# A change to a kernel

A Trainium2 kernel in raw Bass. Each change is traced through the code before it is run; then its result is given, and at the end why.

## The inputs

From the reference program:

~~~python
kernel_name = 'mk_conv_preact_d4_conv_nchw64_r2_4673d9'
~~~

The reference program's inputs, by name, type and shape:

~~~text
x: float32 [8, 32, 128, 128]
L0_conv_conv_w: float32 [32, 32, 3, 3]
L0_conv_conv_b: float32 [32]
L0_conv_bn_gamma: float32 [32]
L0_conv_bn_beta: float32 [32]
L0_conv_filt_x: float32 [1, 1, 3, 3]
L0_conv_filt_y: float32 [1, 1, 3, 3]
L1_conv_weight: float32 [32, 32, 3, 3]
L1_conv_bias: float32 [32]
L1_conv_op_w: float32 [81, 9]
L1_conv_op_b: float32 [81]
L2_conv_gate_w: float32 [1]
L2_conv_gate_b: float32 [1]
L3_conv_w1r: float32 [32, 32, 16, 16]
L3_conv_w1i: float32 [32, 32, 16, 16]
L3_conv_w2r: float32 [32, 32, 16, 16]
L3_conv_w2i: float32 [32, 32, 16, 16]
L3_conv_conv_w: float32 [32, 32, 3, 3]
L3_conv_conv_b: float32 [32]
~~~

## The kernel

This version passes the check below. Parts that the changes do not touch are left out, as marked.

~~~python
from contextlib import ExitStack
import concourse.bass as bass
from concourse import mybir
F32 = mybir.dt.float32
BF16 = mybir.dt.bfloat16
ALU = mybir.AluOpType
ACT = mybir.ActivationFunctionType
AX = mybir.AxisListType
B, C, H, W = 8, 32, 128, 128
P = 128
G = P // C
RB = H // G
PW = W + 2
CR = 4
CHUNKS = RB // CR
NPX = CR * W
TAPS = 9
STACKS = 3
COMBOS = 21
MODES = 16
KX = 2 * MODES
BIAS_ROWS = 3
PAIRS = [(0, 0), (1, 0), (2, 0), (0, 1), (1, 1), (0, 2)]
KROWS = BIAS_ROWS + TAPS * len(PAIRS)
GN_EPS = BN_EPS = 1e-5
MAG_EPS = 1e-6
START = 4
PR, PC = 3, 4
PIX = PR * PC
LANES = (PR + 2) * (PC + 2)
PHASES = PC + 2
NU = W // PC
HP = H + 1
ROWS = B * HP + 2
XROW = PHASES * NU * C
NROW = PHASES * NU
STEPS = TAPS * PIX
NV = 4
BLOCKS = -(-B * HP // (PR * 4 * NV))
FILL = 8
FILLS = -(-STEPS // FILL)
UG = 4
HALF_U = NU // 2
MAINS = 2 * NU // UG
FILL_AFTER = {0: (0,), 2: (1, 2), 3: (3,), 4: (4,), 5: (5,), 6: (6,), 7: (7,), 8: (8,), 10: (9, 10), 11: (11,), 12: (12,), 13: (13,)}
PIECES_D = (3, 7, 11, 15)
T2 = 2 * C
MIX_BANK = 4
QUAD = 4
QC = C // 4
XROWS = RB + 2
XSPAN = XROWS * PW
HALVES = 2
YPW = W + 4
CONST = {}
# ... lines 56 to 60 left out
NCONST = _at
def tap_pair(s, q):
    if s < 18:
        return (4 * (s // 9) + q, s % 9)
    k = 4 * (s - 18) + q
    return (8, k) if k < TAPS else None
def columns_of(m):
    return min(NV, (B * HP // PR - 4 * NV * m) // 4)
def first_row(m, q):
    return PR * (4 * NV * m + columns_of(m) * q)
def pieces(m):
    return [i for i in range(MAINS) if columns_of(m) == NV or i // 4 % 2 == 0]
def mains(m, i):
    return MAINS * m + len([n for n in pieces(m) if n < i])
def copies(m, i):
    by_d = len(PIECES_D) * m + len([n for n in pieces(m) if n < i and n in PIECES_D])
    return mains(m, i) - by_d, by_d
def piece_before(m, i, n):
    at = mains(m, i) - n
    m = min(at // MAINS, BLOCKS - 1)
    return m, pieces(m)[at - MAINS * m]
def fill_bank(f):
    return MIX_BANK + 2 * ((f + 1) % 2)
def fill_steps(f):
    return min(FILL, STEPS - FILL * f) // 2
class Ticks:
    def __init__(self, eng, sem):
        self.eng, self.sem, self.n = eng, sem, 0
    def inc(self, ins):
        ins.then_inc(self.sem, 1)
        self.n += 1
        return ins
    def wait(self):
        self.eng.wait_ge(self.sem, self.n)
def after(eng, sem, n):
    if n > 0:
        eng.wait_ge(sem, n)
def four_layers(nc, x, conv0_w, conv0_b, bn_gamma, bn_beta, filt_x, filt_y, conv1_w, mix1_w, conv1_b, op_rows,
                gate_w, gate_b, w1r, w1i, w2r, w2i, conv3_w, conv3_b, consts, out):
    def dram(name, shape, dt=F32):
        return nc.dram_tensor(name, shape, dt, kind="Internal")
# ... lines 102 to 111 left out
    def image_rows(t, b, n):
        return bass.AP(tensor=t, offset=(b * HP + 1) * n, ap=[[n, H], [1, n]])
    def separators(t, n):
        return bass.AP(tensor=t, offset=0, ap=[[HP * n, B + 1], [1, n]])
    def last_row(t, n):
        return bass.AP(tensor=t, offset=(ROWS - 1) * n, ap=[[n, 1], [1, n]])
    def image(t, b):
        return t[b].rearrange("c h w -> h c w")
    def layer1_image(b):
        return l1_dram.ap()[b * HP:b * HP + H]
    with ExitStack() as ctx:
        def sb(name, shape, dt=F32):
            return ctx.enter_context(nc.sbuf_tensor(name, shape, dt))
        def once(name):
            return ctx.enter_context(nc.semaphore(name))
        counted = []
        def sem(name):
            counted.append(once(name))
            return counted[-1]
        def two(name, make=once):
            return [make(name + "0"), make(name + "1")]
        arena = sb("arena", [P, 48300])
# ... lines 134 to 166 left out
        ps = ctx.enter_context(nc.psum_tensor("ps", [P, 8, NPX], F32))
        def part(at, n, rows=P):
            return arena[0:rows, at:at + n]
        def planes(at, width=W):
            return part(at, C * width).rearrange("p (c w) -> p c w", c=C)
        raw = [part(12288, 4096), part(16384, 4096)]
# ... lines 173 to 179 left out
        def phases(at):
            return part(at, XROW).rearrange("p (f u c) -> p f u c", f=PHASES, u=NU)
        xt = [planes(0), planes(22656)]
        yt = [planes(4096), planes(8192)]
        yp = [planes(12288, YPW), planes(26752, YPW)]
        xn1 = [phases(16512), phases(30976)]
        sqr = part(37120, 2048).rearrange("p (q u c) -> p q u c", q=2, u=NU)
        sq = part(39168, 2 * NPX).rearrange("p (a n) -> p a n", a=2)
        circ = part(40192, 8 * P).rearrange("p (a n) -> p a n", a=8)
        w_op = part(0, STEPS * T2).rearrange("p (s l) -> p s l", l=T2)
        ops = [part(at, STEPS * NV * NU) for at in (6912, 20736)]
        ysb = part(34560, 4 * HALF_U * STEPS).rearrange("p (t h u s) -> p t h u s", t=2, h=2, u=HALF_U)
        delta = part(41472, STEPS)
        norms = part(41580, 2 * 2 * NV * NU).rearrange("p (a t n) -> p a t n", a=2, t=2)
        w_mix = part(42092, TAPS * T2).rearrange("p (k o) -> p k o", o=T2)
        xs = part(42668, NV * HALF_U * T2).rearrange("p (e j u c) -> p e j u c", e=2, j=2, c=T2)
        stag = part(46764, NV * PR * W).rearrange("p (n a w) -> p n a w", n=NV, a=PR)
        xd = [planes(8192), planes(0), planes(4096)]
        ld = [planes(16384), planes(28996)]
        ld_first = planes(12288)
        xn3 = [planes(12288), planes(20480)]
        cpad = [part(24576 + XSPAN * n, XSPAN).rearrange("p (r w) -> p r w", w=PW) for n in range(2)]
        lo3 = part(33416, 2 * G * NPX).rearrange("p (a g n) -> p a g n", a=2, g=G)
        z = part(37512, C * 2 * KX).rearrange("p (c r x) -> p c r x", c=C, r=2)
        cs = part(39560, 2 * 2 * 4 * MODES * B).rearrange("p (r t x y b) -> p r t x y b", r=2, t=2, x=4, y=MODES)
        crossed = part(41608, 2 * NPX).rearrange("p (a n) -> p a n", a=2)
        wm = part(8192, 4 * C * 64).rearrange("p (t k m) -> p t k m", t=2, k=2 * C)
        ys = part(37512, 2048).rearrange("p (a b m) -> p a b m", a=8, b=B)
        v2 = part(8192, C * B * 2 * MODES, KX).rearrange("p (o b m) -> p o b m", o=C, b=B)
        v2b = part(31044, C * 2 * MODES, KX).rearrange("p (o m) -> p o m", o=C)
        u = part(28996, 2048).rearrange("p (m n) -> p m n", m=C // 2)
        xe = [planes(0), planes(20480), planes(24576)]
        le = [planes(4096), planes(16384), planes(32068)]
        def const(name, rows=P):
            a, b = CONST[name]
            return k[0:rows, a:b]
        dogm = const("dog").rearrange("p (a n) -> p a n", a=5)
        sobm = const("sobel").rearrange("p (a n) -> p a n", a=5)
        dftw = const("dft_w").rearrange("p (r n) -> p r n", r=2)
        idftw = const("idft_w")
        class Norm:
            def __init__(self, name, slot=0):
                self.slot = slot
                self.stats, self.mean, self.dev, self.var, self.shifted, self.root, self.out = (
                    once(f"{name}_{s}") for s in ("stats", "mean", "dev", "var", "shifted", "root", "out"))
                self.ready = once(f"{name}_ready") if name != "gn0" else None
        gn0, gn1, gn2, gn3 = Norm("gn0"), Norm("gn1"), Norm("gn2"), Norm("gn3", 2)
        const_loaded, shift_loaded, par_loaded, zero_ready, init_done, w0_loaded = (once(n) for n in (
            "const_loaded", "shift_loaded", "par_loaded", "zero_ready", "init_done", "w0_loaded"))
        zero_made, zero_stored, op_taken, op_placed, op_loaded, mix_loaded, delta_ready, ends_zero = (once(n) for n in (
            "zero_made", "zero_stored", "op_taken", "op_placed", "op_loaded", "mix_loaded", "delta_ready", "ends_zero"))
        step = once("step")
        conv0_mm, conv0_evac, conv0_stat = (once(n) for n in ("conv0_mm", "conv0_evac", "conv0_stat"))
        x_loaded, y_stored = two("x_loaded"), two("y_stored")
# ... lines 234 to 243 left out
        xd_loaded, x3_stored = ([once(f"{n}{i}") for i in range(3)] for n in ("xd_loaded", "x3_stored"))
        ld_loaded, l3_stored = two("ld_loaded"), two("l3_stored")
        x2_done, gray_mm, gray_done, dog_mm, dog_copy, sob_mm, sob_sq, mag_sum, mag_root, att_tanh, gain_done, att_mul, x3_done = (once(n) for n in (
            "x2_done", "gray_mm", "gray_done", "dog_mm", "dog_copy", "sob_mm", "sob_sq", "mag_sum", "mag_root", "att_tanh", "gain_done", "att_mul", "x3_done"))
        bands_ready, halo_ready, dfth_mm, dfth_copy, dftw_mm, dftw_copy, conv3_mm, conv3_evac = (once(n) for n in (
            "bands_ready", "halo_ready", "dfth_mm", "dfth_copy", "dftw_mm", "dftw_copy", "conv3_mm", "conv3_evac"))
        wm_loaded, spec_mm, spec_cross, spec_copy, spec_stored, spec_loaded = (once(n) for n in (
            "wm_loaded", "spec_mm", "spec_cross", "spec_copy", "spec_stored", "spec_loaded"))
        xe_loaded, le_loaded, out_stored = ([sem(f"{n}{i}") for i in range(3)] for n in ("xe_loaded", "le_loaded", "out_stored"))
        slice_done, idfth_mm, idfth_copy, idftw_mm, out_mul, out_done = (sem(n) for n in (
            "slice_done", "idfth_mm", "idfth_copy", "idftw_mm", "out_mul", "out_done"))
        def settle(eng):
            eng.nop(nofuse=True)
        block = ctx.enter_context(nc.Block())
        PARS = 8
        ZEROS = 5
        PLACED = TAPS * PR * 4
        def op_quads(m):
            n = columns_of(m) * NU
            return ops[m % 2][:, 0:STEPS * n].rearrange("p (g x s) -> p g x s", x=n, s=QUAD)
        def own_quads(m, f):
            return op_quads(m)[:, 2 * f:2 * f + -(-fill_steps(f) // 2), :, :]
        @block.sync
        def _(sp):
            def rows_in(tile, src, loaded):
                for h0 in (0, H // 2):
                    sp.dma_start(tile[h0:h0 + H // 2, :, :], src[h0:h0 + H // 2]).then_inc(loaded, 16)
            def x_in(b):
                own = x[b].rearrange("c (g r) w -> g c (r w)", g=G)
                rows = x[b].rearrange("c (g r) w -> g c r w", g=G)
                for g in range(G):
                    sp.dma_start(raw[b % 2][C * g:C * g + C, :], own[g]).then_inc(x_loaded[b % 2], 16)
                for g in range(1, G):
                    sp.dma_start(halo[C * g:C * g + C, b % 2, 0, :], rows[g - 1, :, RB - 1, :]).then_inc(x_loaded[b % 2], 16)
                    sp.dma_start(halo[C * g - C:C * g, b % 2, 1, :], rows[g, :, 0, :]).then_inc(x_loaded[b % 2], 16)
            def zeros_out():
                sp.wait_ge(zero_made, 1)
                sp.dma_start(separators(xcl, XROW), zero[0:B + 1, :]).then_inc(zero_stored, 16)
                sp.dma_start(last_row(xcl, XROW), zero[0:1, :]).then_inc(zero_stored, 16)
                sp.dma_start(separators(nimg, NROW), zero[0:B + 1, 0:NROW]).then_inc(zero_stored, 16)
                sp.dma_start(last_row(nimg, NROW), zero[0:1, 0:NROW]).then_inc(zero_stored, 16)
                sp.dma_start(w_dram.ap(), zero[:, 0:STEPS * C]).then_inc(zero_stored, 16)
            def operator_in():
                for j in range(TAPS):
                    cols = slice(18 * P, 18 * P + TAPS * C) if j == 8 else slice(TAPS * P * (j // 4), TAPS * P * (j // 4 + 1))
                    rows = op_rows[BIAS_ROWS - 1:BIAS_ROWS + TAPS, cols]
                    if j == 8:
                        own = rows.rearrange("r (k c) -> r k c", c=C)[:, :, 0:PC]
                    else:
                        own = rows.rearrange("r (k q c) -> r k q c", q=4, c=C)[:, :, j % 4, 0:PC]
                    sp.dma_start(op_dram.ap()[j], own).then_inc(op_taken, 16)
            def place_tap(j):
                dy, dx = divmod(j, 3)
                for a in range(PR):
                    col = PC * a * C + (PC + 2) * (a + dy) + dx
                    for my in range(3):
                        lane = (PC + 2) * (a + my)
                        dst = bass.AP(tensor=w_dram, offset=lane * STEPS * C + col, ap=[[PIX * C, 3 * TAPS], [STEPS * C + C + 1, PC]])
                        src = op_dram.ap()[j, 1 + 3 * my:4 + 3 * my].rearrange("r k b -> (r k) b")
                        sp.dma_start(dst, src, allow_slow_non_contiguous=True).then_inc(op_placed, 16)
                    dst = bass.AP(tensor=w_dram, offset=LANES * STEPS * C + col, ap=[[PIX * C, TAPS], [C + 1, PC]])
                    sp.dma_start(dst, op_dram.ap()[j, 0], allow_slow_non_contiguous=True).then_inc(op_placed, 16)
# ... lines 306 to 338 left out
            def norms_in(m):
                n = columns_of(m)
                for g in range(4):
                    for t in range(2):
                        rows = bass.AP(tensor=nimg, offset=first_row(m, 2 * t + g % 2) * NROW, ap=[[NU, LANES], [PR * NROW, n], [1, NU]])
                        dst = norms[C * g:C * g + LANES, m % 2, t, 0:n * NU].rearrange("p (n u) -> p n u", u=NU)
                        sp.dma_start(dst, rows).then_inc(norms_loaded[m % 2], 16)
            def pixels_in(m, half, e):
                for q in range(4):
                    for j in range(2):
                        src = bass.AP(tensor=xcl, offset=(first_row(m, q) + PR * (2 * e + j)) * XROW + HALF_U * C * half,
                                      ap=[[NU * C, LANES], [C, HALF_U], [1, C]])
                        dst = xs[C * q:C * q + LANES, e, j, :, C * (q % 2):C * (q % 2) + C]
                        sp.dma_start(dst, src).then_inc(xs_loaded[e], 16)
            def layer1_out(m):
                n = columns_of(m)
                for q in range(4):
                    dst = bass.AP(tensor=l1_dram, offset=first_row(m, q) * C * W, ap=[[W, C], [C * W, PR * n], [1, W]])
                    sp.dma_start(dst, stag[C * q:C * q + C, 0:n, :, :].rearrange("p n a w -> p (n a) w")).then_inc(l1_stored, 16)
# ... lines 358 to 396 left out
            def x1_in(t):
                sp.dma_start(xd[t % 3], x1_dram[t]).then_inc(xd_loaded[t % 3], 16)
            def l1_in(t):
                rows_in(ld_first if t == 0 else ld[t == 1], layer1_image(t), ld_loaded[t % 2])
# ... lines 401 to 423 left out
            sp.wait_ge(l1_stored, 64 * BLOCKS)
            def bands_out(t, half):
                bands = l3_dram[t].rearrange("c (g e j r) w -> e j c g (r w)", g=G, e=HALVES, j=4)
                sp.wait_ge(conv3_evac, 2 * t + half + 1)
                for j in range(4):
                    sp.dma_start(bands[half, j], lo3[C * j:C * j + C, half, :, :]).then_inc(l3_stored[half], 16)
            sp.wait_ge(x2_done, 4)
            l1_in(2)
            def weights_in():
                sp.wait_ge(x3_stored[(B - 2) % 3], 16 * ((B - 2) // 3 + 1))
                sp.wait_ge(bands_ready, B - 1)
                sp.wait_ge(dfth_mm, 4 * (B - 1))
                for r, t, w in ((0, 0, w1r), (1, 0, w1i), (0, 1, w2r), (1, 1, w2i)):
                    for q in range(4):
                        sp.dma_start(wm[C * q:C * q + C, t, C * r:C * r + C, :],
                                     w[:, :, 4 * q:4 * q + 4, :].rearrange("i o x y -> i o (x y)")).then_inc(wm_loaded, 16)
            def x3_in(b):
                sp.dma_start(xe[b % 3], x3_dram[b]).then_inc(xe_loaded[b % 3], 16)
            def l3_in(b):
                rows_in(le[b % 3], image(l3_dram, b), le_loaded[b % 3])
            for t in range(B):
                if t == B - 1:
# ... lines 446 to 448 left out
                if t >= 2:
                    bands_out(t - 2, 1)
                if t + 3 < B:
                    sp.wait_ge(x2_done, 4 * (t + 3))
# ... lines 453 to 457 left out
                if t >= 1:
                    bands_out(t - 1, 0)
            for half in range(2):
                sp.wait_ge(l3_stored[half], 64 * (B - 2))
            sp.wait_ge(x3_stored[(B - 3) % 3], 16 * ((B - 3) // 3 + 1))
            l3_in(0)
            l3_in(1)
            sp.wait_ge(gn3.out, 4 * B)
            sp.wait_ge(x3_stored[(B - 1) % 3], 16 * ((B - 1) // 3 + 1))
            x3_in(0)
            sp.wait_ge(bands_ready, B)
            sp.wait_ge(dfth_mm, 4 * B)
            x3_in(1)
            bands_out(B - 2, 1)
            sp.wait_ge(conv3_mm, 2 * (B - 1))
            x3_in(2)
            for t in range(2):
                sp.wait_ge(spec_copy, 2 * t + 2)
                for q in range(4):
                    first = MODES * t + 4 * q
                    sp.dma_start(spec_dram[first:first + 4].rearrange("x o m -> o x m"),
                                 ys[C * q:C * q + C, 4 * t:4 * t + 4, :, :].rearrange("p x b m -> p x (b m)")).then_inc(spec_stored, 16)
            sp.wait_ge(spec_stored, 16 * 8)
            sp.dma_start(arena[0:KX, 8192:8192 + C * B * 2 * MODES], spec_dram.rearrange("x o m -> x (o m)")).then_inc(spec_loaded, 16)
            for half in range(HALVES):
                bands_out(B - 1, half)
            for half in range(2):
                sp.wait_ge(l3_stored[half], 64 * B)
            l3_in(2)
            for b in range(B):
                sp.wait_ge(out_done, START + 8 * (b + 1))
                sp.dma_start(image(out, b), xe[b % 3]).then_inc(out_stored[b % 3], 16)
                if b + 3 < B:
                    l3_in(b + 3)
                if 1 <= b and b + 2 < B:
                    sp.wait_ge(out_stored[(b - 1) % 3], START + 16 * ((b - 1) // 3 + 1))
                    x3_in(b + 2)
            for b in range(B - 3, B):
                sp.wait_ge(out_stored[b % 3], START + 16 * (b // 3 + 1))
        @block.tensor
        def _(pe):
            def group_means(gn, n):
                pe.wait_ge(gn.stats, n + 1)
                after(pe, gn.shifted, n)
                for half, e in enumerate((1, 4)):
                    m = pe.matmul(ps[:, 4, 0:C], const("mean"), st[:, :, e], start=half == 0, stop=half == 1)
                m.then_inc(gn.mean, 1)
            def group_vars(gn, n):
                pe.wait_ge(gn.dev, n + 1)
                for half in range(2):
                    m = pe.matmul(ps[:, 4, 0:C], const("var"), dev[:, :, half], start=half == 0, stop=half == 1)
                m.then_inc(gn.var, 1)
            def conv(weights, tile, half, bank, taps=range(TAPS)):
                for tap in taps:
                    dy, dx = divmod(tap, 3)
                    for j in range(4):
                        r = 4 * CR * half + CR * j + dy
                        for g in range(G):
                            m = pe.matmul(ps[C * j:C * j + C, bank + g, :], weights[C * g:C * g + C, dy, dx, :],
                                          tile[C * g:C * g + C, r:r + CR, dx:dx + W], start=tap == 0, stop=tap == TAPS - 1)
                return m
# ... lines 519 to 521 left out
            def image_means(b):
                pe.wait_ge(gn0.stats, b + 1)
                after(pe, conv0_evac, 2 * (b - 1))
                pe.matmul(ps[:, 4, 0:1], const("same_o"), agg0[:, 0:1], start=True, stop=True).then_inc(gn0.mean, 1)
                pe.wait_ge(gn0.dev, b + 1)
                pe.matmul(ps[:, 5, 0:1], const("same_o"), col0[:, 2:3], start=True, stop=True).then_inc(gn0.var, 1)
            def conv0(b, half):
                pe.wait_ge(gn0.out, b + 1)
                after(pe, conv0_evac, 2 * b + half - 1)
                conv(w_conv0, xpad[b % 2], half, 4 * half).then_inc(conv0_mm, 1)
# ... lines 532 to 543 left out
            def filter5(h, n):
                pe.wait_ge(relu_done, 4 * h + n // 2 + 1)
                after(pe, c5_used, 8 * h + n - 1)
                for d in range(5):
                    m = pe.matmul(ps[:, n % 2, :], circ[:, d, :], yp[h % 2][:, 4 * n:4 * n + 4, 4 - d:4 - d + W], start=d == 0, stop=d == 4)
                m.then_inc(c5_mm, 1)
            def filter3(h, n):
                after(pe, c3_sq, 8 * h + n - 1)
                for d in range(3):
                    m = pe.matmul(ps[:, 2 + n % 2, :], circ[:, 5 + d, :], yp[h % 2][:, 4 * n:4 * n + 4, 4 - d:4 - d + W], start=d == 0, stop=d == 2)
                m.then_inc(c3_mm, 1)
# ... lines 555 to 631 left out
            def blur(t):
                pe.wait_ge(gray_done, t + 1)
                for d in range(5):
                    m = pe.matmul(ps[:, 5, W:2 * W], dogm[:, d, :], gray[:, d:d + W], start=d == 0, stop=d == 4)
                m.then_inc(dog_mm, 1)
            def sobel(t):
                pe.wait_ge(dog_copy, t + 1)
                for n, d in enumerate((0, 2)):
                    m = pe.matmul(ps[:, 5, 2 * W:3 * W], sobm[:, n, :], dog[:, d:d + W], start=n == 0, stop=n == 1)
                for d in range(3):
                    m = pe.matmul(ps[:, 5, 3 * W:4 * W], sobm[:, 2 + d, :], dog[:, d:d + W], start=d == 0, stop=d == 2)
                m.then_inc(sob_mm, 1)
            def dft_rows(t, n):
                pe.wait_ge(gn3.out, 4 * t + n + 1)
                after(pe, dfth_copy, 4 * t + n - 1)
                for c in range(QC * n, QC * n + QC):
                    at = 2 * KX * (c % QC)
                    m = pe.matmul(ps[:, 6 + n % 2, at:at + 2 * KX], xn3[t % 2][:, c, :], const("dft_h"), start=True, stop=True)
                m.then_inc(dfth_mm, 1)
            def dft_columns(t):
                pe.wait_ge(dfth_copy, 4 * (t + 1))
                after(pe, dftw_copy, 2 * t)
                for half in range(2):
                    for xx in range(4):
                        for q in range(4):
                            for r in range(2):
                                at = 256 + (4 * half + xx) * 2 * MODES
                                m = pe.matmul(ps[C * q:C * q + C, 4, at:at + 2 * MODES], z[:, :, r, MODES * half + 4 * q + xx],
                                              dftw[:, r, :], start=r == 0, stop=r == 1)
                m.then_inc(dftw_mm, 1)
            def gray_sum(t, n):
                pe.wait_ge(gn2.out, 4 * t + n + 1)
                if n == 0:
                    after(pe, sob_sq, t)
                for c in range(QC * n, QC * n + QC):
                    m = pe.matmul(ps[:, 5, 0:W], ident[:, :], xn3[t % 2][:, c, :], start=c == 0, stop=c == C - 1)
                if n == 3:
                    m.then_inc(gray_mm, 1)
            def conv3(t, half, taps):
                if taps[0] == 0:
                    if half == 0:
                        pe.wait_ge(halo_ready, t + 1)
                    after(pe, conv3_evac, 2 * t + half)
                m = conv(w_conv3, cpad[t % 2], half, 0, taps)
                if taps[-1] == TAPS - 1:
                    m.then_inc(conv3_mm, 1)
# ... lines 678 to 682 left out
            TAP_PARTS = ((0, 1, 2), (3, 4, 5), (6, 7, 8))
            for t in range(-2, B + 1):
                for n in range(4):
                    if t >= 2 and n < 2:
                        conv3(t - 2, 1, TAP_PARTS[n + 1])
                    if 0 <= t + 1 < B:
                        gray_sum(t + 1, n)
# ... lines 690 to 698 left out
                for n in range(4):
                    if 1 <= t < B and n < 3:
                        conv3(t - 1, 0, TAP_PARTS[n])
                    if 0 <= t < B:
                        dft_rows(t, n)
# ... lines 704 to 708 left out
                if 0 <= t < B:
                    if t + 2 < B:
                        pe.wait_ge(gn2.shifted, t + 3)
                    dft_columns(t)
                if 1 <= t < B:
                    conv3(t - 1, 1, TAP_PARTS[0])
            def mix_spectrum():
                for grp in range(4):
                    for m_ in range(KX):
                        x8, ky = 2 * grp + m_ // MODES, m_ % MODES
                        t, xx = divmod(x8, 4)
                        for q in range(4):
                            rows, at = slice(C * q, C * q + C), 2 * C * (q % 2)
                            m = pe.matmul(ps[at:at + 2 * C, 4 * (q // 2) + grp, 16 * m_:16 * m_ + 16], wm[rows, t, :, xx * MODES + ky],
                                          cs[rows, :, t, xx, ky, :], start=True, stop=True)
                    m.then_inc(spec_mm, 1)
            pe.wait_ge(wm_loaded, 16 * 16)
            pe.wait_ge(dftw_copy, 2 * B)
            pe.wait_ge(conv3_evac, 2 * (B - 1))
            mix_spectrum()
            pe.wait_ge(spec_copy, 4)
            for half in range(HALVES):
                conv3(B - 1, half, range(TAPS))
            pe.wait_ge(conv3_evac, 2 * B)
            with pe.Fori(0, B) as b:
                pe.wait_ge(slice_done, START + b + 1)
                for half in range(2):
                    if half == 0:
                        pe.wait_ge(idfth_copy, START + 2 * b)
                    settle(pe)
                    for j in range(8 * half, 8 * half + 8):
                        for q in range(4):
                            c, s = 2 * j + q // 2, q % 2
                            m = pe.matmul(ps[C * q:C * q + C, j // 4, H * (j % 4):H * (j % 4) + H], v2b[:, c, :],
                                          const("idft_h", KX)[:, H * s:H * s + H], start=True, stop=True)
                    m.then_inc(idfth_mm, 1)
                for half in range(2):
                    pe.wait_ge(idfth_copy, START + 2 * b + half + 1)
                    for q in range(4):
                        pe.wait_ge(out_mul, START + 8 * b + 4 * half + q - 3)
                        for c in range(16 * half + q, 16 * half + 16, 4):
                            rows, at = slice(2 * C * (c % 2), 2 * C * (c % 2) + 2 * C), W * (c % 16 // 4)
                            m = pe.matmul(ps[:, 4 + q, at:at + W], u[rows, c // 2, :], idftw[rows, :], start=True, stop=True)
                        m.then_inc(idftw_mm, 1)
        @block.scalar
        def _(act):
            for q in range(G):
                for dx in range(3):
                    act.dma_start(w_conv0[C * q:C * q + C, :, dx, :], conv0_w[C * dx:C * dx + C, :, :]).then_inc(w0_loaded, 16)
            act.wait_ge(const_loaded, 32)
            act.wait_ge(init_done, 1)
            def band_out(image, tile, half, stored):
                bands = image.rearrange("c (g e j r) w -> e j c g (r w)", g=G, e=HALVES, j=4)
                for j in range(4):
                    act.dma_start(bands[half, j], tile[C * j:C * j + C, half, :, :]).then_inc(stored[half], 16)
            for b in range(B):
                for half in range(HALVES):
                    act.wait_ge(conv0_mm, 2 * b + half + 1)
                    after(act, y_stored[half], 64 * b)
                    after(act, conv0_stat, 2 * b + half - 1)
                    for n in range(2):
                        m = nc.scalar.activation(ylo[:, half, 2 * n:2 * n + 2, :].rearrange("p g n -> p (g n)"),
                                                 ps[:, 4 * half + 2 * n:4 * half + 2 * n + 2, :].rearrange("p a n -> p (a n)"),
                                                 ACT.Identity, bias=bias[:, 0:1])
                    m.then_inc(conv0_evac, 1)
                    act.wait_ge(conv0_evac, 2 * b + half + 1)
                    band_out(y_dram[b], ylo, half, y_stored)
            def group_root(gn, n):
                act.wait_ge(gn.shifted, n + 1)
                nc.scalar.activation(root[:, :], sd[:, :], ACT.Sqrt).then_inc(gn.root, 1)
            def normalise(gn, n, q, tile, src):
                act.wait_ge(gn.ready, n + 1)
                for c in range(QC * q, QC * q + QC):
                    m = nc.scalar.activation(tile[:, c], src[:, c], ACT.Identity,
                                             scale=rstd[:, gn.slot + n % 2, c:c + 1], bias=nmr[:, gn.slot + n % 2, c:c + 1])
                m.then_inc(gn.out, 1)
            def relu(h, q):
                if q == 0:
                    act.wait_ge(yt_loaded[h % 2], 32 * (h // 2 + 1))
                    after(act, c3_mm, 8 * (h - 1))
                for c in range(QC * q, QC * q + QC):
                    m = nc.scalar.activation(yp[h % 2][:, c, 4:YPW], yt[h % 2][:, c, :], ACT.Relu, scale=bn_a[:, c:c + 1], bias=bn_b[:, c:c + 1])
                m.then_inc(relu_main, 1)
                act.wait_ge(relu_main, 4 * h + q + 1)
                tile = yp[h % 2][:, QC * q:QC * q + QC, :]
                nc.scalar.copy(tile[:, :, 0:4], tile[:, :, W:YPW]).then_inc(relu_done, 1)
            def gradient(h, n):
                act.wait_ge(c3_mm, 8 * h + n + 1)
                after(act, c3_used, 8 * h + n - 1)
                nc.scalar.activation(sq[:, n % 2, :], ps[:, 2 + n % 2, :], ACT.Square).then_inc(c3_sq, 1)
            def squares(h, q):
                if q == 0:
                    act.wait_ge(gn1.out, 4 * (h + 1))
                after(act, norm_sum, 4 * h + q - 1)
                nc.scalar.activation(sqr[:, q % 2, :, :], xn1[h % 2][:, 1 + q, :, :], ACT.Square).then_inc(norm_sq, 1)
            def norm_roots(h):
                act.wait_ge(norm_sum, 4 * (h + 1))
                after(act, norm_stored[(h - 1) % 2], 16 * ((h - 1) // 2 + 1))
                if h == 0:
                    act.wait_ge(ends_zero, 1)
                own = r2[:, :].rearrange("p (q u) -> p q u", q=PC)
                nc.scalar.activation(rn6[:, 1:1 + PC, :], own, ACT.Sqrt)
                nc.scalar.activation(rn6[:, 0, 1:NU], own[:, PC - 1, 0:NU - 1], ACT.Sqrt)
                nc.scalar.activation(rn6[:, PHASES - 1, 0:NU - 1], own[:, 0, 1:NU], ACT.Sqrt).then_inc(norm_root, 1)
            def by_phase(par):
                return xn1[par][:, 1:1 + PC, :, :].rearrange("p f u c -> p c u f")
            def by_column(tile):
                return tile.rearrange("p c (u f) -> p c u f", f=PC)
# ... lines 817 to 838 left out
            def tanh_out(m, f):
                n, sub = columns_of(m) * NU, fill_steps(f)
                act.wait_ge(fill_mm, FILLS * m + f + 1)
                after(act, main_mm, MAINS * (m - 1))
                raw_op = ps[:, fill_bank(f):fill_bank(f) + 2, 0:sub * n]
                own = own_quads(m, f)
                if sub == QUAD:
                    own = own.rearrange("p g x s -> p g (x s)")
                else:
                    own = own[:, 0].rearrange("p x (a s) -> p a x s", a=2)
                    raw_op = raw_op.rearrange("p a (x s) -> p a x s", s=sub)
                nc.scalar.activation(own, raw_op, ACT.Tanh).then_inc(fill_tanh, 1)
            def products_out(m, i):
                e, bank = i // 4 % 2, 2 * (mains(m, i) % 2)
                act.wait_ge(main_mm, mains(m, i) + 1)
                after(act, mix_mm, 2 * m + 2 * i // MAINS)
                u = UG * (i % 4)
                nc.scalar.copy(ysb[:, :, e, u:u + UG, :].rearrange("p t u s -> p t (u s)"), ps[:, bank:bank + 2, 0:UG * STEPS]).then_inc(main_out_a, 1)
            for f in range(FILLS):
                tanh_out(0, f)
# ... lines 859 to 870 left out
            def dft_out(t, n):
                act.wait_ge(dfth_mm, 4 * t + n + 1)
                if n == 0:
                    after(act, dftw_mm, t)
                nc.scalar.copy(z[:, QC * n:QC * n + QC, :, :].rearrange("p c r x -> p (c r x)"), ps[:, 6 + n % 2, :]).then_inc(dfth_copy, 1)
            def spectrum(t):
                act.wait_ge(dftw_mm, t + 1)
                sp_ = ps[:, 4, 256:256 + 8 * 2 * MODES].rearrange("p (x r y) -> p r x y", x=8, r=2)
                for r in range(2):
                    nc.scalar.activation(cs[:, r, :, :, :, t:t + 1].rearrange("p t x y b -> p (t x) (y b)"),
                                         sp_[:, r, :, :], ACT.Copy).then_inc(dftw_copy, 1)
            def conv3_out(t, half):
                act.wait_ge(conv3_mm, 2 * t + half + 1)
                after(act, l3_stored[half], 64 * t)
                for n in range(2):
                    m = nc.scalar.activation(lo3[:, half, 2 * n:2 * n + 2, :].rearrange("p g n -> p (g n)"),
                                             ps[:, 2 * n:2 * n + 2, :].rearrange("p a n -> p (a n)"),
                                             ACT.Identity, bias=bias[:, 2:3])
                m.then_inc(conv3_evac, 1)
            for t in range(-2, B + 1):
                if 0 <= t + 1 < B:
# ... lines 892 to 895 left out
                    act.wait_ge(gray_mm, t + 2)
                    nc.scalar.copy(gray[:, 2:W + 2], ps[:, 5, 0:W]).then_inc(gray_done, 1)
                if t >= 2:
                    conv3_out(t - 2, 1)
                if 0 <= t + 1 < B:
                    act.wait_ge(dog_mm, t + 2)
                    nc.scalar.copy(dog[:, 1:W + 1], ps[:, 5, W:2 * W]).then_inc(dog_copy, 1)
                    act.wait_ge(sob_mm, t + 2)
                    after(act, gain_done, t + 1)
# ... lines 905 to 915 left out
                            dft_out(t, q - 2)
                if 0 <= t + 1 < B:
                    act.wait_ge(mag_root, t + 2)
                    nc.scalar.activation(r2[:, :], rn[:, :], ACT.Tanh, scale=gate_h[:, 0:1], bias=gate_h[:, 1:2]).then_inc(att_tanh, 1)
                if 0 <= t < B:
                    dft_out(t, 2)
                if t + 2 < B:
                    group_root(gn2, t + 2)
                if 0 <= t < B:
                    dft_out(t, 3)
                if 1 <= t < B:
                    conv3_out(t - 1, 0)
                if 0 <= t < B:
                    spectrum(t)
            for grp in range(4):
                act.wait_ge(spec_mm, grp + 1)
                after(act, spec_copy, grp - 1)
                for q in range(4):
                    at = 2 * C * (q % 2) + C
                    m = nc.scalar.copy(crossed[C * q:C * q + C, grp % 2, :], ps[at:at + C, 4 * (q // 2) + grp, :])
                m.then_inc(spec_cross, 1)
            for half in range(HALVES):
                conv3_out(B - 1, half)
            act.wait_ge(spec_loaded, 16)
            with act.Fori(0, B) as b:
                act.wait_ge(idfth_mm, START + 2 * b)
                nc.scalar.copy(v2b, v2[:, :, bass.ds(b, 1), :].rearrange("p o b m -> p (o b) m")).then_inc(slice_done, 1)
                for half in range(2):
                    act.wait_ge(idfth_mm, START + 2 * b + half + 1)
                    act.wait_ge(idftw_mm, START + 8 * b)
                    for n in range(2):
                        m = nc.scalar.copy(u[:, 8 * half + 4 * n:8 * half + 4 * n + 4, :].rearrange("p a n -> p (a n)"), ps[:, 2 * half + n, :])
                    m.then_inc(idfth_copy, 1)
        @block.gpsimd
        def _(pool):
            for s in counted:
                pool.sem_inc(s, START)
            nc.gpsimd.memset(powers[:, :], -0.5)
            nc.gpsimd.memset(bsm[:, 6:7], 0.0).then_inc(init_done, 1)
            pool.wait_ge(init_done, 1)
            nc.gpsimd.memset(zero, 0.0).then_inc(zero_made, 1)
            nc.gpsimd.memset(w_mix, 0.0)
            nc.gpsimd.memset(xs, 0.0).then_inc(tiles_zero, 1)
            for b in range(B):
                pool.wait_ge(gn0.shifted, b + 1)
                nc.gpsimd.tensor_tensor(col0[:, 3:4], col0[:, 3:4], powers[:, 0:1], ALU.pow).then_inc(gn0.root, 1)
            pool.wait_ge(gn0.shifted, B + 1)
            nc.gpsimd.tensor_tensor(root[:, :], sd[:, :], powers[:, :], ALU.pow).then_inc(gn0.root, 1)
            for h in range(B):
                pool.wait_ge(gn1.out, 4 * (h + 1))
                tile = xn1[h % 2]
                nc.gpsimd.tensor_copy(tile[:, 0, 1:NU, :], tile[:, PC, 0:NU - 1, :])
                nc.gpsimd.tensor_copy(tile[:, PHASES - 1, 0:NU - 1, :], tile[:, 1, 1:NU, :]).then_inc(edge_done, 1)
                if h == B - 2:
                    pool.wait_ge(x1_stored[0], 16 * (B // 2))
                    nc.gpsimd.memset(w_op, 0.0).then_inc(op_zero, 1)
            def quarter(tile, q):
                return tile[:, QC * q:QC * q + QC, :]
            def tail_sum(i):
                tile, l1 = xd[i % 3], ld_first if i == 0 else ld[i == 1]
                pool.wait_ge(xd_loaded[i % 3], 16 * (i // 3 + 1))
                pool.wait_ge(ld_loaded[i % 2], 32 * (i // 2 + 1))
                for q in range(4):
                    nc.gpsimd.tensor_tensor(quarter(tile, q), quarter(tile, q), quarter(l1, q), ALU.add).then_inc(x2_done, 1)
            tail_sum(0)
            tail_sum(1)
            for t in range(B):
                after(pool, halo_ready, t)
                if t + 2 < B:
                    tail_sum(t + 2)
                    pool.wait_ge(x2_done, 4 * (t + 3))
                tile = cpad[t % 2]
                pool.wait_ge(bands_ready, t + 1)
                for g in range(G):
                    above, own, below = (slice(C * (n % G), C * (n % G) + C) for n in (g - 1, g, g + 1))
                    nc.gpsimd.tensor_copy(tile[own, 0, :], tile[above, RB, :])
                    m = nc.gpsimd.tensor_copy(tile[own, XROWS - 1, :], tile[below, 1, :])
                m.then_inc(halo_ready, 1)
        @block.vector
        def _(dve):
            def quarter(tile, q):
                return tile[:, QC * q:QC * q + QC, :]
            def group_stats(tile, c0, n):
                for c in range(c0, c0 + n):
                    m = nc.vector.bn_stats(st[:, c, :], tile[:, c, :])
                return m
# ... lines 1002 to 1014 left out
            def group_shift(gn, n):
                dve.wait_ge(gn.var, n + 1)
                nc.vector.tensor_scalar(sd[:, :], ps[:, 4, 0:C], GN_EPS, None, ALU.add).then_inc(gn.shifted, 1)
            def group_scale(gn, n, t):
                dve.wait_ge(gn.root, n + 1)
                t.inc(nc.vector.reciprocal(rstd[:, gn.slot + n % 2, :], root[:, :]))
                t.wait()
                nc.vector.scalar_tensor_tensor(out=nmr[:, gn.slot + n % 2, :], in0=mu[:, :], scalar=-1.0, in1=rstd[:, gn.slot + n % 2, :],
                                               op0=ALU.mult, op1=ALU.mult).then_inc(gn.ready, 1)
# ... lines 1024 to 1057 left out
            def image_stats(b):
                for half in range(HALVES):
                    dve.wait_ge(conv0_evac, 2 * b + half + 1)
                    for g in range(G):
                        m = nc.vector.bn_stats(bst[:, (HALVES * b + half) * G + g, :], ylo[:, half, g, :])
                    m.then_inc(conv0_stat, 1)
            def operator_parts():
                nc.vector.memset(norms, 1.0)
                eye = const("eye_o")
                for tap in range(TAPS):
                    dy, dx = divmod(tap, 3)
                    for a in range(PR):
                        at, lane = PIX * tap + PC * a, (PC + 2) * (a + dy) + dx
                        m = nc.vector.tensor_copy(delta[:, at:at + PC], eye[:, lane:lane + PC])
                m.then_inc(delta_ready, 1)
                dve.wait_ge(par_loaded, 16 * PARS)
                nc.vector.tensor_scalar(gate_h[:, :], gate[:, :], 0.5, None, ALU.mult)
# ... lines 1075 to 1087 left out
            def circulants(taps):
                dve.wait_ge(shift_loaded, 16 * (2 + 3 * G))
                for d in taps:
                    for a in range(5 if d < 5 else 3):
                        s = f5[:, a, d:d + 1] if d < 5 else f3[:, 3 * a + d - 5:3 * a + d - 4]
                        if a == 0:
                            t.inc(nc.vector.tensor_scalar(circ[:, d, :], shift[:, a, :], s, None, ALU.mult))
                        else:
                            t.inc(nc.vector.scalar_tensor_tensor(out=circ[:, d, :], in0=shift[:, a, :], scalar=s, in1=circ[:, d, :],
                                                                 op0=ALU.mult, op1=ALU.add))
                        t.wait()
            image_norm(0)
            for b in range(B):
# ... lines 1101 to 1107 left out
                if b in (4, 5, 6, 7):
                    circulants((2 * b - 8, 2 * b - 7))
            dve.wait_ge(conv0_stat, B * HALVES)
            nc.vector.bn_aggr(bagg[:, :], bst[:, :, :].rearrange("p a s -> p (a s)")).then_inc(bn_dev, 1)
            dve.wait_ge(bn_mat, 1)
# ... lines 1113 to 1142 left out
            def curvature(h, n):
# ... lines 1144 to 1146 left out
                dve.wait_ge(c5_mm, 8 * h + n + 1)
                nc.vector.tensor_tensor(own, own, ps[:, n % 2, :], ALU.add).then_inc(c5_used, 1)
                dve.wait_ge(c3_sq, 8 * h + n + 1)
                dve.wait_ge(c5_used, 8 * h + n + 1)
                nc.vector.tensor_tensor(own, own, sq[:, n % 2, :], ALU.add).then_inc(c3_used, 1)
                dve.wait_ge(c3_used, 8 * h + n + 1)
                m = group_stats(xt[h % 2], 4 * n, 4)
                if n == 7:
                    m.then_inc(gn1.stats, 1)
            def half_norm(h):
                dve.wait_ge(gn1.ready, h + 1)
                dve.wait_ge(xn1_stored[h % 2], 16 * (h // 2))
                for q in (2, 3):
                    for c in range(QC * q, QC * q + QC):
                        m = nc.vector.tensor_scalar(xn1[h % 2][:, 1:1 + PC, :, c].rearrange("p f u -> p u f"),
                                                    xt[h % 2][:, c, :].rearrange("p (u f) -> p u f", f=PC), rstd[:, gn1.slot + h % 2, c:c + 1],
                                                    nmr[:, gn1.slot + h % 2, c:c + 1], ALU.mult, ALU.add)
                    m.then_inc(gn1.out, 1)
            def channel_sums(h, q):
                dve.wait_ge(norm_sq, 4 * h + q + 1)
                nc.vector.tensor_reduce(r2[:, NU * q:NU * q + NU], sqr[:, q % 2, :, :], AX.X, ALU.add).then_inc(norm_sum, 1)
# ... lines 1168 to 1181 left out
            def add_delta(m, f):
                n, steps = columns_of(m) * NU, 2 * fill_steps(f)
                own = own_quads(m, f)
                d = delta[:, FILL * f:FILL * f + steps].rearrange("p (g x s) -> p g x s", x=1, s=QUAD).to_broadcast([P, steps // QUAD, n, QUAD])
                dve.wait_ge(fill_tanh, FILLS * m + f + 1)
                nc.vector.tensor_tensor(own, own, d, ALU.add).then_inc(op_done, 1)
            def mixed_out(m, half):
                n = columns_of(m)
                dve.wait_ge(mix_mm, 2 * m + half + 1)
                if half == 0:
                    after(dve, l1_stored, 64 * m)
                cols = W // 2
                for v in range(n):
                    at = HALF_U * PIX * (v // 2)
                    own = stag[:, v, :, cols * half:cols * half + cols].rearrange("p a (u b) -> p u a b", b=PC)
                    mixed = ps[:, MIX_BANK + v % 2, at:at + HALF_U * PIX].rearrange("p (u a b) -> p u a b", a=PR, b=PC)
                    done = nc.vector.tensor_scalar(own, mixed, bias[:, 1:2], None, ALU.add)
                done.then_inc(mix_out, 1)
            def products_out(m, i):
                e, bank = i // 4 % 2, 2 * (mains(m, i) % 2)
                dve.wait_ge(main_mm, mains(m, i) + 1)
                after(dve, mix_mm, 2 * m + 2 * i // MAINS)
                u = UG * (i % 4)
                nc.vector.tensor_copy(ysb[:, :, e, u:u + UG, :].rearrange("p t u s -> p t (u s)"), ps[:, bank:bank + 2, 0:UG * STEPS]).then_inc(main_out_d, 1)
# ... lines 1206 to 1219 left out
            def tail_stats(i):
                for q in range(4):
                    dve.wait_ge(x2_done, 4 * i + q + 1)
                    m = group_stats(xd[i % 3], QC * q, QC)
                m.then_inc(gn2.stats, 1)
# ... lines 1225 to 1237 left out
            def magnitude(i):
                dve.wait_ge(sob_sq, i + 1)
                after(dve, att_mul, 4 * i)
                nc.vector.scalar_tensor_tensor(out=ra[:, :], in0=r2[:, :], scalar=MAG_EPS, in1=rn[:, :], op0=ALU.add, op1=ALU.add).then_inc(mag_sum, 1)
            def attention(i):
                dve.wait_ge(att_tanh, i + 1)
                nc.vector.tensor_scalar(ra[:, :], r2[:, :], 0.5, 1.5, ALU.mult, ALU.add).then_inc(gain_done, 1)
            def bands(i):
                rows = xn3[i % 2].rearrange("p c w -> p w c")
                out_ = cpad[i % 2][:, 1:RB + 1, :].rearrange("p r w -> p w r")
                after(dve, conv3_mm, 2 * (i - 1))
                dve.wait_ge(gn3.out, 4 * (i + 1))
                nc.vector.transpose(out_[:, 1:W + 1, :], rows)
                nc.vector.transpose(out_[:, 0:1, :], rows[:, W - 1:W, :])
                nc.vector.transpose(out_[:, PW - 1:PW, :], rows[:, 0:1, :]).then_inc(bands_ready, 1)
# ... lines 1253 to 1284 left out
            for b in range(B):
                x3, l3 = xe[b % 3], le[b % 3]
                dve.wait_ge(xe_loaded[b % 3], START + 16 * (b // 3 + 1))
                dve.wait_ge(le_loaded[b % 3], START + 32 * (b // 3 + 1))
                for half in range(2):
                    for q in range(4):
                        dve.wait_ge(idftw_mm, START + 8 * b + 4 * half + q + 1)
                        def pick(tile):
                            return tile[:, 16 * half:16 * half + 16, :].rearrange("p (n q) w -> p n q w", q=4)[:, :, q, :]
                        g = ps[:, 4 + q, :].rearrange("p (n w) -> p n w", n=4)
                        nc.vector.tensor_tensor(pick(l3), pick(l3), g, ALU.mult).then_inc(out_mul, 1)
                        dve.wait_ge(out_mul, START + 8 * b + 4 * half + q + 1)
                        nc.vector.tensor_tensor(pick(x3), pick(x3), pick(l3), ALU.add).then_inc(out_done, 1)
def _by_column(w_oikk):
    import numpy as np
    return np.transpose(w_oikk, (3, 1, 2, 0)).reshape(3 * C, 3, C)
def _stacked(w_oikk):
    import numpy as np
    w = np.transpose(w_oikk.reshape(C, C, TAPS), (2, 1, 0))
    r = np.zeros((4, C, STACKS, C), w.dtype)
    for j in range(TAPS):
        r[j % 4, :, j // 4, :] = w[j]
    return r.reshape(P, STACKS, C)
def _constants():
    import numpy as np
    k = np.zeros((P, NCONST + 5 * P), np.float64)
    def put(name, a):
        lo, hi = CONST[name]
        k[:a.shape[0], lo:hi] = a
# ... lines 1314 to 1336 left out
    put("idft_w", np.tile(np.concatenate([cw, -sw, -sw, -cw], 0), (2, 1)))
# ... lines 1338 to 1340 left out
def kernel(**inputs):
# ... lines 1342 to 1358 left out
    tile4 = lambda a: np.tile(a.reshape(C, 1), (G, 1))
# ... lines 1360 to 1371 left out
    for name, a in arrays.items():
        a = np.ascontiguousarray(a)
        given["in_" + name] = a
        args.append(nc.dram_tensor("in_" + name, a.shape, mybir.dt.from_np(a.dtype), kind="ExternalInput").ap())
    args.append(nc.dram_tensor("out_0", (B, C, H, W), F32, kind="ExternalOutput").ap())
# ... lines 1377 to 1380 left out
~~~

## The check

Each version is built for the chip and then run in the instruction-level simulator with its race detector on. The run must end, and the outputs must be finite and agree with the reference within bounds. A version can fail by a data race, a semaphore race, a deadlock, NaN or inf, wrong values, a read of memory that it has not written, or a refusal by the build. The simulator fills memory that was never written with NaN and refuses most reads of bytes that still belong to an earlier tile.

## Change 1, to the kernel above

~~~diff
--- before.py
+++ after.py
@@ -479,12 +479,13 @@
                                  ys[C * q:C * q + C, 4 * t:4 * t + 4, :, :].rearrange("p x b m -> p x (b m)")).then_inc(spec_stored, 16)
             sp.wait_ge(spec_stored, 16 * 8)
             sp.dma_start(arena[0:KX, 8192:8192 + C * B * 2 * MODES], spec_dram.rearrange("x o m -> x (o m)")).then_inc(spec_loaded, 16)
-            for half in range(HALVES):
-                bands_out(B - 1, half)
-            for half in range(2):
-                sp.wait_ge(l3_stored[half], 64 * B)
+            bands_out(B - 1, 0)
             l3_in(2)
+            bands_out(B - 1, 1)
             for b in range(B):
+                if b == 1:
+                    for half in range(2):
+                        sp.wait_ge(l3_stored[half], 64 * B)
                 sp.wait_ge(out_done, START + 8 * (b + 1))
                 sp.dma_start(image(out, b), xe[b % 3]).then_inc(out_stored[b % 3], 16)
                 if b + 3 < B:
@@ -727,10 +728,9 @@
             pe.wait_ge(conv3_evac, 2 * (B - 1))
             mix_spectrum()
             pe.wait_ge(spec_copy, 4)
-            for half in range(HALVES):
-                conv3(B - 1, half, range(TAPS))
-            pe.wait_ge(conv3_evac, 2 * B)
-            with pe.Fori(0, B) as b:
+            conv3(B - 1, 0, range(TAPS))
+            pe.wait_ge(conv3_evac, 2 * B - 1)
+            def inverse(b):
                 pe.wait_ge(slice_done, START + b + 1)
                 for half in range(2):
                     if half == 0:
@@ -750,6 +750,12 @@
                             rows, at = slice(2 * C * (c % 2), 2 * C * (c % 2) + 2 * C), W * (c % 16 // 4)
                             m = pe.matmul(ps[:, 4 + q, at:at + W], u[rows, c // 2, :], idftw[rows, :], start=True, stop=True)
                         m.then_inc(idftw_mm, 1)
+            inverse(0)
+            pe.wait_ge(idfth_copy, START + 2)
+            conv3(B - 1, 1, range(TAPS))
+            pe.wait_ge(conv3_evac, 2 * B)
+            with pe.Fori(1, B) as b:
+                inverse(b)
         @block.scalar
         def _(act):
             for q in range(G):
@@ -934,18 +940,24 @@
                     at = 2 * C * (q % 2) + C
                     m = nc.scalar.copy(crossed[C * q:C * q + C, grp % 2, :], ps[at:at + C, 4 * (q // 2) + grp, :])
                 m.then_inc(spec_cross, 1)
-            for half in range(HALVES):
-                conv3_out(B - 1, half)
+            conv3_out(B - 1, 0)
             act.wait_ge(spec_loaded, 16)
-            with act.Fori(0, B) as b:
+            def image_slice(b, own):
                 act.wait_ge(idfth_mm, START + 2 * b)
-                nc.scalar.copy(v2b, v2[:, :, bass.ds(b, 1), :].rearrange("p o b m -> p (o b) m")).then_inc(slice_done, 1)
+                nc.scalar.copy(v2b, v2[:, :, own, :].rearrange("p o b m -> p (o b) m")).then_inc(slice_done, 1)
+            def columns_out(b):
                 for half in range(2):
                     act.wait_ge(idfth_mm, START + 2 * b + half + 1)
                     act.wait_ge(idftw_mm, START + 8 * b)
                     for n in range(2):
                         m = nc.scalar.copy(u[:, 8 * half + 4 * n:8 * half + 4 * n + 4, :].rearrange("p a n -> p (a n)"), ps[:, 2 * half + n, :])
                     m.then_inc(idfth_copy, 1)
+            image_slice(0, slice(0, 1))
+            columns_out(0)
+            conv3_out(B - 1, 1)
+            with act.Fori(1, B) as b:
+                image_slice(b, bass.ds(b, 1))
+                columns_out(b)
         @block.gpsimd
         def _(pool):
             for s in counted:
~~~

### Trace

1. Hunks in diff order.
   - SP: `bands_out(B - 1, 0)`, then `l3_in(2)`, then `bands_out(B - 1, 1)`. The waits `l3_stored[half] >= 64 * B` move to trip b == 1 of the output loop. Touched: lo3, le[2], l3_dram, l3_stored, le_loaded[2].
   - PE: conv3 of image 7, half 0, then a wait for conv3_evac 15. The loop body becomes `inverse(b)`. `inverse(0)` now precedes conv3 half 1, and the loop runs from 1. Touched: banks 0-7, cpad[1], v2b, u.
   - ACT: `conv3_out(B - 1, 0)`, the image 0 slice and columns, `conv3_out(B - 1, 1)`, then a loop from 1. Touched: v2b, u, lo3.

2. Addresses, in fp32 words of `arena` per partition.
   - XROWS = 32 + 2 = 34 and PW = 130, so XSPAN = 4420.
   - cpad[0] = 24576..28996 and cpad[1] = 28996..33416. Image 7 uses `cpad[t % 2]`, which is cpad[1].
   - lo3 = 33416..37512: half 0 is 33416..35464 and half 1 is 35464..37512.
   - u = 28996..31044, on 128 partitions. v2b = 31044..32068, on partitions 0..31 (KX = 32).
   - le[0] = 4096..8192, le[1] = 16384..20480, le[2] = 32068..36164. v2 = 8192..16384.

3. Can the semaphore chain still finish?
   - PE conv3(7, 0) needs conv3_evac >= 14, which is met. It raises conv3_mm to 15.
   - ACT `conv3_out(7, 0)` needs 15 and l3_stored[0] >= 448, fed by the earlier `bands_out(6, 0)`. It raises conv3_evac to 15, so PE continues to `inverse(0)`.
   - ACT waits for spec_loaded 16, whose DMA SP issues before `bands_out(7, 0)`. The slice waits for idfth_mm >= 4, already there from START, and raises slice_done to 5. PE's wait for START + 0 + 1 = 5 passes.
   - `columns_out(0)` waits for idfth_mm 5 and 6 and raises idfth_copy to 5 and 6. PE's second-half idftw matmuls wait for out_mul from 5 on, which DVE supplies from xe[0] and le[0]; both loads were issued earlier.
   - PE passes idfth_copy >= 6 and runs conv3(7, 1), so conv3_mm is 16. ACT raises conv3_evac to 16, and SP's `bands_out(7, 1)` goes on.
   - At b == 1, l3_stored reaches 512 on both halves. Trip 1 on PE waits for slice_done 6, and the last trip for 12; the loop counters start where the peeled trip left them. No cycle appears.

4. PSUM. conv3 half 0 writes banks 0-3 and is evacuated (conv3_evac 15) before `inverse(0)` writes banks 0-3. Those are copied out (idfth_copy 6) before conv3 half 1 writes the same banks. DVE reads only banks 4-7 at that time. Slice 1 on ACT follows `conv3_out(7, 1)`, and PE waits for conv3_evac 16 before `inverse(1)`. The banks are ordered.

5. Does `l3_in(2)` read finished data in l3_dram? The earlier waits `l3_stored[half] >= 64 * (B - 2)` cover it: lo3 half 0 for image 6 is filled only after l3_stored[0] reaches 384, so the extra increments of `bands_out(6, 0)` cannot stand in for images 0..5. Half 1 has exactly 384 issued there. Image 2 is complete. In trip 0, `l3_in(3)` reads image 3, also complete. Images 6 and 7 are read at b = 3 and b = 4, after the moved wait. The source side closes.

6. Does `l3_in(2)` have a free destination? It runs `rows_in(le[2], ...)`, two DMAs of 64 partitions over 32068..36164. That range holds all of lo3 half 0 (33416..35464) and the words 35464..36164 of lo3 half 1.
   - Just before it, `bands_out(7, 0)` starts four DMAs that read `lo3[C * j:C * j + C, 0, :, :]`, counted on l3_stored[0]. SP then issues `l3_in(2)` with no wait between them.
   - The trusted order would have to come from both DMAs sitting on SP's queue. The Trainium skill's DMA page (Bandwidth & Descriptors) states that completion is not FIFO per issuing engine and that nothing orders DMAs across the 16 engines; only the full completion count does. The removed wait for 64 * B on l3_stored[0] was that count, and its new place at b == 1 comes after the load.
   - The load's writes and the store's reads of lo3 half 0 are therefore unordered, on every schedule.

7. The same load against ACT. `conv3_out(7, 1)` writes lo3 half 1 at 35464..37512 after conv3_mm 16 and l3_stored[1] >= 448. Neither follows le_loaded[2], so 35464..36164 gets two unordered writers. `bands_out(7, 1)` then reads those words beside the load. Depending on arrival, either the stored bands of image 7 or the l3 operand of image 2 is damaged.

8. The same load against PE. conv3(7, 1) reads rows r = 16 + 4j + dy and on, up to row 33, which is words 31076..33416 of cpad[1]. The load writes 32068..33416 of them. PE waits for slice_done, idfth_copy and out_mul, none tied to le_loaded[2]. Half 0 reads only rows 0..17 (up to 31336), so it is clear of le[2]. Another unordered pair stands.

9. v2b and u against conv3(7, 1). u covers 28996..31044, below row 16 at 31076, so half 1 does not read it. v2b covers 31044..32068 on partitions 0..31, and conv3 with g = 0 reads `tile[0:32, ...]` rows 16 to 23 there. `image_slice(0, ...)` writes v2b before slice_done 5, and PE waits for that before conv3(7, 1). This pair is ordered, in the wrong direction: the convolution of image 7, half 1, reads spectrum data in place of band rows. That gives wrong finite values on every schedule, seen only when outputs are compared.

10. Operands. `v2[:, :, slice(0, 1), :]` has the same shape as the `bass.ds` form, so the rearrange gives [32, 32, 32] as before. `pe.Fori(1, B)` and `act.Fori(1, B)` start matching loops. No illegal operand appears.

11. Weighing. Two faults are certain. The overwritten cpad[1] rows give wrong values, which need the final comparison to show. The load into le[2] beside the store from lo3 half 0 has no ordering at all, and a race detector meets it during the run, before any output is compared. The forecast is a data race, with wrong values behind it.

Verdict before the run: it fails with a data race (chance of passing: 2 in 100).

### Result

The version failed with a data race.

~~~text
RaceCondition: Single-core race (core 0)
READ(arena) without proper synchronization with prior op WRITE(arena) that updates le_loaded2 to 20, but this READ only waited on le_loaded2 >= 0. The prior op is SDMA packets on HWDGE queue of SP (qSPDynamicHW) engines 0,1,2,3,4,5,6,7,8,9,10,11,12,13,14,15 (#1378 on engine 0).
Prior Instruction I-1682 :  SP DMACopy out=[dt.float32@arena_set+32068:[[48300, 64], [128, 32], [1, 128]]] in=[dt.float32@l3_dram_set+1048576:[[128, 64], [16384, 32], [1, 128]]] queue=qSPDynamicHW mode=Copy oob_is_err=True cce_op=AluOpType.bypass single_packet=False ant_dge_precooked=False  update:S[le_loaded2]+=16
Current Instruction I-21992 :  PE Matmult out=[dt.float32@ps_set+131072:[[4096, 32], [1, 512]]] in=[dt.float32@arena_set+31596:[[48300, 32], [130, 4], [1, 128]], dt.float32@w_conv3_set:[[288, 32], [1, 32]]] start_tensor_calc=True stop_tensor_calc=False tile_size=(32, 32) tile_position=(0, 32) 
~~~

## Trying a fix

Step 8: PE reads row 20 onward (+31596, 31596..32114) beside `l3_in(2)` at +32068 (`le_loaded2`: START + 16 = 20). Moving this load behind the `l3_stored` waits also closes steps 6 and 7. Step 9 needs `v2b` moved off `cpad[1]`: dead `cs` words at 39560 serve.

~~~diff
--- before.py
+++ after.py
@@ -207,5 +207,5 @@
         ys = part(37512, 2048).rearrange("p (a b m) -> p a b m", a=8, b=B)
         v2 = part(8192, C * B * 2 * MODES, KX).rearrange("p (o b m) -> p o b m", o=C, b=B)
-        v2b = part(31044, C * 2 * MODES, KX).rearrange("p (o m) -> p o m", o=C)
+        v2b = part(39560, C * 2 * MODES, KX).rearrange("p (o m) -> p o m", o=C)
         u = part(28996, 2048).rearrange("p (m n) -> p m n", m=C // 2)
         xe = [planes(0), planes(20480), planes(24576)]
@@ -481,5 +481,4 @@
             sp.dma_start(arena[0:KX, 8192:8192 + C * B * 2 * MODES], spec_dram.rearrange("x o m -> x (o m)")).then_inc(spec_loaded, 16)
             bands_out(B - 1, 0)
-            l3_in(2)
             bands_out(B - 1, 1)
             for b in range(B):
@@ -487,4 +486,5 @@
                     for half in range(2):
                         sp.wait_ge(l3_stored[half], 64 * B)
+                    l3_in(2)
                 sp.wait_ge(out_done, START + 8 * (b + 1))
                 sp.dma_start(image(out, b), xe[b % 3]).then_inc(out_stored[b % 3], 16)
~~~

`bands_out(B - 1, 1)` waits for conv3_evac 16, so PE's reads are over, and both counts of 512 finish the stores before le[2] is written. DVE needs le[2] only at b = 2, so no cycle forms. ACT waits for spec_mm 4 before writing 39560..40584, after PE's last reads of `cs`. The main risk is a left-out late user of those words, which is unlikely. Chance of passing: 88 in 100.

The patched version passed the check.

The pass confirms that the three edits together remove the reported race and bring in no fault that the check finds; no run tests the move of `v2b` alone, and the patched version was not run on a chip. It cures the fault. It gives up the early `l3_in(2)`, now issued behind image 0's store, while `inverse(0)` still precedes the last convolution. A place for `le[2]` clear of `cpad[1]` and lo3 would have kept the load early.

## Why change 1 failed

The rule that decides the case is behind the message: an engine's access to bytes that a DMA writes must be ordered after that DMA's completion, as by a wait on its semaphore, or the DMA must be issued only after the access is known to be over.

Before the change the second form held. Each `bands_out(B - 1, half)` follows its conv3_evac count, and both full `l3_stored` counts came before the load. They guarded shared words of `arena` as well as the DRAM data.

The `v2b` fault has another rule: ordered accesses are still wrong if the overwrite comes first. ACT formerly ran `conv3_out(B - 1, 1)`, behind conv3_mm 16, before it filled `v2b`.

A chip could be harmed too, since nothing in the failing version orders the load and PE's read, and image 7 could be convolved from image 2's data. With `v2b` over its rows, it would be wrong on any schedule (not run).

The trace in hindsight. The forecast of a data race was right. Step 11 rested it on step 6's pair, but step 8 names the reported pair, with the load writing "32068..33416 of them" while PE is tied to no `le_loaded[2]`.

The run does not bear out step 11 where it picks "The load into le[2] beside the store from lo3 half 0" as the pair that the race detector meets.

Step 6 goes too far where it says that "only the full completion count does" and calls the pair unordered as a whole, and so does step 11 with "no ordering at all". Within one ring, a later packet's write comes after an earlier packet's read. Nothing orders packets on different engines, so the load can overtake the store only where the two DMAs put the same bytes on different engines. Neither the printed lines nor the message shows whether they do. Step 7's two writers and step 9's `v2b` over rows 16 to 23 were not shown by a run either. All three overlaps recount correctly. The patched version closes the pairs of steps 6 and 7 by order, and step 9's by a separate address for `v2b`.

To carry over. When a load is moved ahead of a wait, or a last convolution behind later work, compare the word ranges of every buffer written in between with the tile still to be read. The removed wait may have guarded shared addresses as well as the DRAM data it names.
